# A change to a kernel

A Trainium2 kernel in raw Bass. Each change is traced through the code before it is run; then its result is given, and at the end why.

## The inputs

From the reference program:

~~~python
kernel_name = 'mk_seq_postln_d2_jaxref_r8_f00da6'
~~~

The reference program's inputs, by name, type and shape:

~~~text
L0_attn_x: float32 [8, 512, 128]
L0_attn_Wq: float32 [128, 128]
L0_attn_Wk: float32 [128, 128]
L0_attn_Wv: float32 [128, 128]
L0_attn_Wfc: float32 [128, 128]
L0_ffn_w_gate: int32 [384, 128]
L0_ffn_w_up: int32 [384, 128]
L0_ffn_w_down: int32 [128, 384]
L1_attn_Wq: float32 [8, 128, 128]
L1_attn_bq: float32 [8, 128]
L1_attn_Wk: float32 [8, 128, 128]
L1_attn_bk: float32 [8, 128]
L1_attn_Wv: float32 [8, 128, 128]
L1_attn_bv: float32 [8, 128]
L1_attn_Wo: float32 [8, 128, 128]
L1_attn_bo: float32 [8, 128]
L1_attn_ln1_s: float32 [8, 128]
L1_attn_ln1_b: float32 [8, 128]
L1_attn_W1: float32 [8, 128, 512]
L1_attn_b1: float32 [8, 512]
L1_attn_W2: float32 [8, 512, 128]
L1_attn_b2: float32 [8, 128]
L1_attn_ln2_s: float32 [8, 128]
L1_attn_ln2_b: float32 [8, 128]
L1_ffn_router_w: float32 [64, 128]
L1_ffn_w_gate: float32 [64, 128, 96]
L1_ffn_w_up: float32 [64, 128, 96]
L1_ffn_w_down: float32 [64, 96, 128]
L1_ffn_ws_gate_up: float32 [128, 192]
L1_ffn_ws_down: float32 [96, 128]
~~~

## The kernel

This version passes the check below. Parts that the changes do not touch are left out, as marked.

~~~python
from contextlib import ExitStack
import concourse.bass as bass
from concourse import mybir
F32 = mybir.dt.float32
BF16 = mybir.dt.bfloat16
I32 = mybir.dt.int32
U32 = mybir.dt.uint32
ALU = mybir.AluOpType
ACT = mybir.ActivationFunctionType
AX = mybir.AxisListType
P = 128
D = 128
TOKENS = 8 * 512
TILE = 128
NT = TOKENS // TILE
CH = 512
NC = TOKENS // CH
TPC = CH // TILE
HEADS, HD = 16, 8
HIDDEN, NJ = 384, 3
BLOCKS = 8
FF, NF = 512, 4
E, TOPK, CAP, FE = 64, 8, 64, 96
PAIRS = E // 2
# ... lines 25 to 41 stand in the diff
    if head < n // unroll:
        with eng.Fori(head, n // unroll) as k:
            for u in range(unroll):
                body(k, u)
    for s in range(n, n + depth):
        body(s // unroll, s % unroll)
def beyond(t, n):
    return not isinstance(t, int) or t >= n
class Shared:
    def __init__(self, nc, ctx):
        sb = lambda n, s, t=F32: ctx.enter_context(nc.sbuf_tensor(n, s, t))
        self.ps = [ctx.enter_context(nc.psum_tensor(f"bank{i}", [P, 512], F32)) for i in range(8)]
# ... lines 54 to 56 left out
        self.eps5, self.eps6, self.mhalf = sb("eps5", [P, TPC]), sb("eps6", [P, TPC]), sb("mhalf", [P, TPC])
        self.iota_p, self.iota_pf = sb("iota_p", [P, 1], I32), sb("iota_pf", [P, 1])
        self.iota_c, self.place_of = sb("iota_c", [P, CAP], I32), sb("place_of", [P, P], BF16)
        self.xt, self.xt0 = sb("xt", [P, TOKENS]), sb("xt0", [P, TOKENS])
        self.base = sb("base", [P, NT, D])
        self.zeros = sb("zeros", [P, 2048])
        self.rows = nc.dram_tensor("rows", [TOKENS, ROW], F32).ap()
        self.contrib = nc.dram_tensor("contrib", [DUMP, D], F32).ap()
        self.x_ready = ctx.enter_context(nc.semaphore("x_ready"))
# ... lines 66 to 96 left out
def cleared_later(nc, ctx, prefix):
# ... lines 98 to 102 left out
    def sem(name):
        made.append(nc.alloc_semaphore(name=prefix + name))
        return made[-1]
    return sem
def stage_a(nc, k, a):
    with ExitStack() as ctx:
        sb = lambda n, s, t=F32: ctx.enter_context(nc.sbuf_tensor("a_" + n, s, t))
        sem = cleared_later(nc, ctx, "a_")
        wqkv, wfc = sb("wqkv", [P, 3 * D]), sb("wfc", [P, D])
# ... lines 112 to 123 left out
        ps = k.ps
# ... lines 125 to 131 left out
        var, var_done = sb("var", [P, 2, 1]), sem("var_done")
        soft, topped, rden_done = sem("soft"), sem("topped"), sem("rden_done")
        block = ctx.enter_context(nc.Block())
        DEPTH = 9
# ... lines 136 to 138 left out
        def _(sp):
            sp.dma_start(wqkv[:], a["wqkv"]).then_inc(w_in, 16)
            sp.dma_start(wfc[:], a["wfc"]).then_inc(w_in, 16)
            def step(kk, u):
                if live(kk, u, 0, NT):
                    g, t, r = lagged(kk, u, 0)
                    if beyond(t, 2):
                        sp.wait_ge(qkv_done, t - 1)
                    sp.dma_start(x_in[:, r, :], a["xt"][:, bass.ds(t * TILE, TILE)]).then_inc(x_here[r], 16)
                if live(kk, u, L_FC, NT):
                    g, t, r = lagged(kk, u, L_FC)
                    if beyond(t, 2):
                        sp.wait_ge(dsem, (t - 2) * 2 + 1)
                    sp.dma_start(x_res[:, r, :], a["x"][bass.ds(t * TILE, TILE), :]).then_inc(r_here[r], 16)
            steps(sp, NT, DEPTH, step)
        @block.tensor
        def _(pe):
            pe.wait_ge(w_in, 32)
            def step(kk, u):
                if live(kk, u, L_SC, NT):
# ... lines 159 to 162 left out
                    for d in range(HD):
                        mm = pe.matmul(ps[2 + r][:, 0:256], k.ident[:], prod[:, r, d, :], start=d == 0, stop=d == HD - 1)
# ... lines 165 to 171 left out
                if live(kk, u, L_PV, NT):
# ... lines 173 to 176 left out
                    for j in range(HEADS // 2):
                        mm = pe.matmul(ps[4][:, 0:D], k.ident[:], pvh[:, r, j, :], start=j == 0, stop=j == HEADS // 2 - 1)
# ... lines 179 to 199 left out
        def _(act):
            def step(kk, u):
# ... lines 202 to 225 left out
        def _(dve):
            def step(kk, u):
# ... lines 228 to 291 left out
                if live(kk, u, 0, NT):
# ... lines 293 to 298 left out
                    dve.tensor_tensor(prod[:, r, :, :].rearrange("p d (h t) -> p d h t", h=HEADS),
                                      q.unsqueeze(3).to_broadcast([P, HD, HEADS, HEADS]),
                                      kx.unsqueeze(2).to_broadcast([P, HD, HEADS, HEADS]), ALU.mult).then_inc(prod_done, 1)
            steps(dve, NT, DEPTH, step)
        @block.gpsimd
        def _(pool):
            def step(kk, u):
                if live(kk, u, L_PVP, NT):
                    g, t, r = lagged(kk, u, L_PVP)
                    pool.wait_ge(pvp_done, t + 1)
                    if beyond(t, 2):
                        pool.wait_ge(pv_done, t - 1)
                    h = HEADS // 2
                    pool.tensor_tensor(pvh[:, r, :, :], pv[:, r, 0:h, :], pv[:, r, h:2 * h, :], ALU.add).then_inc(half_done, 1)
                if live(kk, u, L_LN, NT):
                    g, t, r = lagged(kk, u, L_LN)
                    pool.wait_ge(stat_done, t + 1)
                    if beyond(t, 2):
                        pool.wait_ge(xn_done, t - 1)
                    pool.tensor_tensor(var[:, r, :], mv[:, r, 1:2], k.eps5[:, 0:1], ALU.add).then_inc(var_done, 1)
                    pool.wait_ge(var_done, t + 1)
                    pool.tensor_tensor(rstd[:, r, :], var[:, r, :], k.mhalf[:, 0:1], ALU.pow).then_inc(rstd_done, 1)
            steps(pool, NT, DEPTH, step)
class Norm:
    def __init__(self, nc, ctx, sem, name, fwd_bank, back_bank, eps, xn=None, ring=2):
        sb = lambda n, s: ctx.enter_context(nc.sbuf_tensor(f"{name}_{n}", s, F32))
        self.fwd, self.back, self.eps, self.ring = fwd_bank, back_bank, eps, ring
        self.mark, self.y = sb("mark", [P, 1]), sb("y", [P, 2, CH])
        self.st, self.mv = sb("st", [P, TPC, 6]), sb("mv", [P, TPC, 2])
        self.var, self.rstd = sb("var", [P, TPC]), sb("rstd", [P, 2, TPC])
        self.xn = sb("xn", [P, 2, TPC, D]) if xn is None else xn
# ... lines 330 to 344 stand in the diff
def norm_stats(dve, k, L, n, c):
    dve.wait_ge(L.fwd_done, n + 1)
    for j in range(TPC):
        st = dve.bn_stats(L.st[:, j, :], L.fwd[:, j * D:(j + 1) * D])
    st.then_inc(L.stat_done, 1)
    dve.wait_ge(L.stat_done, n + 1)
    dve.tensor_copy(L.mark[:], L.st[:, 0, 0:1])
    for j in range(TPC):
        ag = dve.bn_aggr(L.mv[:, j, :], L.st[:, j, :])
    ag.then_inc(L.aggr_done, 1)
def norm_rstd(pool, k, L, n, c):
    pool.wait_ge(L.aggr_done, n + 1)
    pool.tensor_tensor(L.var[:], L.mv[:, :, 1], L.eps[:], ALU.add).then_inc(L.var_done, 1)
    pool.wait_ge(L.var_done, n + 1)
# ... lines 359 to 372 stand in the diff
def stage_b(nc, k, a):
    with ExitStack() as ctx:
        sb = lambda n, s, t=F32: ctx.enter_context(nc.sbuf_tensor("b_" + n, s, t))
        sem = cleared_later(nc, ctx, "b_")
        wint = sb("wint", [P, 3 * HIDDEN], I32)
        w = sb("w", [P, 3 * HIDDEN])
        sg, h = sb("sg", [P, 2, CH]), sb("h", [P, 2, NJ, CH])
        w_in, w_done = sem("w_in"), sem("w_done")
        gate_done, up_done, silu_done, h_done, down_done = map(sem, "gate_done up_done silu_done h_done down_done".split())
        copied = sem("copied")
        ps = k.ps
        L = Norm(nc, ctx, sem, "b_ln", ps[5], ps[6], k.eps5)
        out_done = k.x_ready
        block = ctx.enter_context(nc.Block())
        DEPTH = 4
        at = lambda c: slice(c * CH, (c + 1) * CH)
        @block.sync
        def _(sp):
            sp.dma_start(wint[:], a["wffn"]).then_inc(w_in, 16)
        @block.tensor
        def _(pe):
            pe.wait_ge(w_done, 1)
            for s in range(NC + DEPTH):
                if s < NC:
                    for j in range(NJ):
# ... lines 398 to 400 left out
                        pe.matmul(ps[m % 2][:], w[:, j * P:(j + 1) * P], k.xt[:, at(s)], start=True, stop=True).then_inc(gate_done, 1)
                        if m >= 2:
                            pe.wait_ge(h_done, m - 1)
                        pe.matmul(ps[2 + m % 2][:], w[:, HIDDEN + j * P:HIDDEN + (j + 1) * P], k.xt[:, at(s)],
                                  start=True, stop=True).then_inc(up_done, 1)
                if 0 <= s - 2 < NC:
                    norm_fwd(pe, k, L, s - 2, s - 2)
                if 0 <= s - 1 < NC:
                    c = s - 1
                    if c >= 1:
                        pe.wait_ge(L.y_ready, c)
                    for j in range(NJ):
                        pe.wait_ge(h_done, NJ * c + j + 1)
                        mm = pe.matmul(ps[4][:], w[:, 2 * HIDDEN + j * P:2 * HIDDEN + (j + 1) * P], h[:, c % 2, j, :],
# ... lines 415 to 421 stand in the diff
                if s < NC:
                    for j in range(NJ):
                        m = NJ * s + j
                        act.wait_ge(gate_done, m + 1)
                        if m >= 2:
                            act.wait_ge(h_done, m - 1)
                        act.activation(sg[:, m % 2, :], ps[m % 2][:], ACT.Silu).then_inc(silu_done, 1)
                if 0 <= s - 3 < NC:
                    c = s - 3
                    act.wait_ge(L.back_done, c + 1)
                    act.activation(k.xt[:, at(c)], L.back[:], ACT.Copy).then_inc(out_done, 1)
        @block.vector
        def _(dve):
            dve.wait_ge(w_in, 16)
            dve.tensor_scalar(w[:], wint[:], 1.0 / 127.0, None, ALU.mult).then_inc(w_done, 1)
            for s in range(NC + DEPTH):
                if 0 <= s - 3 < NC:
                    norm_apply(dve, k, L, s - 3, s - 3)
                if s < NC:
                    for j in range(NJ):
# ... lines 442 to 446 left out
                        dve.tensor_tensor(h[:, s % 2, j, :], sg[:, m % 2, :], ps[2 + m % 2][:], ALU.mult).then_inc(h_done, 1)
                if 0 <= s - 2 < NC:
                    norm_stats(dve, k, L, s - 2, s - 2)
                if 0 <= s - 1 < NC:
                    c = s - 1
                    dve.wait_ge(down_done, c + 1)
                    if c >= 2:
                        dve.wait_ge(L.fwd_done, c - 1)
                    dve.tensor_tensor(L.y[:, c % 2, :], ps[4][:], k.xt[:, at(c)], ALU.add).then_inc(L.y_ready, 1)
        @block.gpsimd
        def _(pool):
            for s in range(NC + DEPTH):
                if 0 <= s - 2 < NC:
                    norm_rstd(pool, k, L, s - 2, s - 2)
                if 0 <= s - 4 < NC:
                    c = s - 4
# ... lines 463 to 676 stand in the diff
        sem = cleared_later(nc, ctx, "d_")
        FAR = 8192.0
        ws = sb("ws", [P, E + 2 * FE])
        wsd = sb("wsd", [FE, D])
        row = sb("row", [P, 4, TPC, ROW])
        zt = sb("zt", [P, 2, CH])
# ... lines 683 to 689 left out
        sg, hs = sb("sg", [FE, CH]), sb("hs", [FE, 2, CH])
        scan, scan_done = sb("scan", [P, TPC * E]), sem("scan_done")
        onesf = sb("onesf", [P, TPC * E])
        pay = sb("pay", [P, NT, 4], BF16)
        ps = k.ps
        L = Norm(nc, ctx, sem, "d_ln", ps[5], ps[6], k.eps5, xn=row[:, :, :, 0:D], ring=4)
        w_in = sem("w_in")
        rows_out = [sem(f"rows_out{i}") for i in range(4)]
        (init, zt_done, lg_done, lgc_done, gate_done, up_done, silu_done, hs_done, down_done, base_done, top_done,
         sh_done, rep_done, ex_done, mask_done, em_done, den_done, rden_done, row_done, maskb_done, macc_done,
         msum_done, pos_done, far_done, place_done, hot_done, tab_done, pay_done) = map(
            sem, "init zt_done lg_done lgc_done gate_done up_done silu_done hs_done down_done base_done top_done "
# ... lines 702 to 704 left out
        at = lambda c: slice(c * CH, (c + 1) * CH)
        STEPS = NC + 6
        @block.sync
        def _(sp):
            sp.dma_start(ws[:], a["ws"]).then_inc(w_in, 16)
            sp.dma_start(wsd[:], a["wsd"]).then_inc(w_in, 16)
            for c in range(NC):
                sp.wait_ge(row_done, 2 * c + 2)
                sp.dma_start(k.rows[c * CH:(c + 1) * CH, :].rearrange("(j p) w -> p j w", p=P), row[:, c % 4, :, :])\
                    .then_inc(rows_out[c % 4], 16)
            for i in range(4):
                sp.wait_ge(rows_out[i], 16 * (NC // 4))
        @block.tensor
        def _(pe):
            pe.wait_ge(w_in, 32)
            for s in range(STEPS):
                c = s
                if c < NC:
                    norm_fwd(pe, k, L, c, c)
                c = s - 2
                if 0 <= c < NC:
                    pe.wait_ge(zt_done, c + 1)
                    if c >= 1:
                        pe.wait_ge(lgc_done, c)
                    for j in range(TPC):
                        mm = pe.matmul(ps[0][:, j * E:(j + 1) * E], zt[:, c % 2, j * P:(j + 1) * P], ws[:, 0:E], start=True, stop=True)
                    mm.then_inc(lg_done, 1)
                    if c >= 1:
                        pe.wait_ge(hs_done, c)
                    pe.matmul(ps[1][0:FE, :], ws[:, E:E + FE], zt[:, c % 2, :], start=True, stop=True).then_inc(gate_done, 1)
# ... lines 735 to 741 stand in the diff
                    if c >= 1:
                        pe.wait_ge(base_done, c)
                    for j in range(TPC):
                        mm = pe.matmul(ps[3][:, j * D:(j + 1) * D], hs[:, c % 2, j * P:(j + 1) * P], wsd[:], start=True, stop=True)
                    mm.then_inc(down_done, 1)
                c = s - 4
                if 0 <= c < NC:
# ... lines 749 to 752 left out
                    for j in range(TPC):
# ... lines 754 to 756 left out
                        for i, (m, v) in enumerate(terms):
                            mm = pe.matmul(ps[4][:, j * E:(j + 1) * E], m[:], v, start=i == 0, stop=i == len(terms) - 1)
                    mm.then_inc(pos_done, 1)
                c = s - 5
                if 0 <= c < NC:
                    pe.wait_ge(pay_done, 1)
                    for j in range(TPC):
                        t = c * TPC + j
                        pe.wait_ge(hot_done, t + 1)
                        for g in range(PAIRS):
                            mm = pe.matmul(ps[7][:, 4 * g:4 * g + 4], hot[:, t % 2, g * P:(g + 1) * P], pay[:, t, :],
                                           start=(t == 0 and g == 0), stop=(t == NT - 1), skip_group_check=True)
                        mm.then_inc(tab_done, 1)
# ... lines 770 to 891 left out
def stage_d_experts(nc, k, a):
    U = 4
    with ExitStack() as ctx:
        sb = lambda n, s, t=F32: ctx.enter_context(nc.sbuf_tensor("e_" + n, s, t))
        sem = cleared_later(nc, ctx, "e_")
        sems = lambda n: [sem(f"{n}{i}") for i in range(U)]
# ... lines 898 to 908 left out
        ps = k.ps
# ... lines 910 to 913 left out
        DEPTH = 5
        L_GOT, L_GU, L_Y, L_SC = 2, 3, 4, 5
        @block.sync
        def _(sp):
            def step(kk, u):
                if live(kk, u, 0, PAIRS, U):
                    g, t, r = lagged(kk, u, 0, U)
                    if beyond(t, U):
                        sp.wait_ge(yp_done, t - U + 1)
                    sp.dma_start(wgu[:, r, :, :], a["wgu"][bass.ds(t * P, P), :].rearrange("p (h w) -> p h w", h=2)).then_inc(w_in[r], 16)
                    sp.dma_start(wd[:, r, :, :], a["wd"][bass.ds(t * FE, FE), :].rearrange("p (h w) -> p h w", h=2)).then_inc(w_in[r], 16)
# ... lines 925 to 927 left out
            def step(kk, u):
                if live(kk, u, 0, PAIRS, U):
                    g, t, r = lagged(kk, u, 0, U)
                    pool.wait_ge(idx_done, t + 1)
                    if beyond(t, U):
                        pool.wait_ge(tr_done, t - U + 1)
                        pool.wait_ge(picks_done, t - U + 1)
                    pool.indirect_dma_start(got[:, r, :], None, k.rows, bass.IndirectOffsetOnAxis(ap=idx[:, r, :], axis=0)).then_inc(g_in[r], 16)
                if live(kk, u, L_SC, PAIRS, U):
                    g, t, r = lagged(kk, u, L_SC, U)
                    pool.wait_ge(dest_done, t + 1)
                    pool.wait_ge(y_done, t + 1)
                    pool.indirect_dma_start(k.contrib, bass.IndirectOffsetOnAxis(ap=dest[:, r, :], axis=0), y[:, r, :], None,
                                            bounds_check=DUMP - 1, oob_is_err=False).then_inc(s_out[r], 16)
# ... lines 942 to 945 left out
        def _(pe):
            def step(kk, u):
# ... lines 948 to 961 left out
                if live(kk, u, L_GU, PAIRS, U):
# ... lines 963 to 967 left out
                    for q in range(2):
                        for e in range(2):
                            mm = pe.matmul(ps[1 + r % 2][0:FE, (2 * q + e) * CAP:(2 * q + e + 1) * CAP], wgu[:, r, e, q * FE:(q + 1) * FE],
# ... lines 971 to 974 left out
        def _(act):
            def step(kk, u):
# ... lines 977 to 997 left out
        def _(dve):
# ... lines 999 to 1011 left out
            def step(kk, u):
# ... lines 1013 to 1032 left out
                if live(kk, u, L_GU, PAIRS, U):
# ... lines 1034 to 1037 left out
                    for e in range(2):
                        cols = slice(e * CAP, (e + 1) * CAP)
# ... lines 1040 to 1042 left out
def stage_d_sum(nc, k, a):
    U = 4
    with ExitStack() as ctx:
        sb = lambda n, s, t=F32: ctx.enter_context(nc.sbuf_tensor("f_" + n, s, t))
        sem = cleared_later(nc, ctx, "f_")
        sems = lambda n: [sem(f"{n}{i}") for i in range(U)]
# ... lines 1049 to 1053 left out
        (tot_done, y_done, st_done, mv_done, var_done, rstd_done, out_done) = map(
            sem, "tot_done y_done st_done mv_done var_done rstd_done out_done".split())
        block = ctx.enter_context(nc.Block())
        DEPTH = 4
        L_SUM, L_OUT = 2, 3
        contrib = k.contrib.rearrange("(t r) d -> t (r d)", r=TOPK)
        @block.sync
        def _(sp):
            def step(kk, u):
                if live(kk, u, 0, NT, U):
                    g, t, r = lagged(kk, u, 0, U)
                    if beyond(t, U):
                        sp.wait_ge(tot_done, t - U + 1)
                    sp.dma_start(con[:, r, :, :].rearrange("p r d -> p (r d)"), contrib[bass.ds(t * P, P), :]).then_inc(c_in[r], 16)
            steps(sp, NT, DEPTH, step, U)
        @block.scalar
        def _(act):
            def step(kk, u):
                if live(kk, u, L_OUT, NT, U):
                    g, t, r = lagged(kk, u, L_OUT, U)
                    act.wait_ge(out_done, t + 1)
                    act.dma_start(a["out"][bass.ds(t * P, P), :], out[:, r, :]).then_inc(o_out[r], 16)
# ... lines 1076 to 1079 left out
        def _(dve):
            dve.memset(mv[:], 0.0).then_inc(clean, 1)
            dve.wait_ge(clean, 1)
            def step(kk, u):
# ... lines 1084 to 1108 left out
        def _(pool):
            def step(kk, u):
                if live(kk, u, L_SUM, NT, U):
                    g, t, r = lagged(kk, u, L_SUM, U)
                    pool.wait_ge(mv_done, t + 1)
                    if beyond(t, 2):
                        pool.wait_ge(rstd_done, t - 1)
                    pool.tensor_tensor(var[:, r % 2, :], mv[:, r, 1:2], k.eps5[:, 0:1], ALU.add).then_inc(var_done, 1)
                    if beyond(t, U):
                        pool.wait_ge(out_done, t - U + 1)
                    pool.wait_ge(var_done, t + 1)
                    pool.tensor_tensor(rstd[:, r, :], var[:, r % 2, :], k.mhalf[:, 0:1], ALU.pow).then_inc(rstd_done, 1)
# ... lines 1121 to 1131 left out
def layout(x):
    import numpy as np
    c = np.ascontiguousarray
    t = lambda w: np.swapaxes(w, -1, -2)
    x = {n: np.asarray(v) for n, v in x.items()}
    tok = x["L0_attn_x"].reshape(TOKENS, D)
    out = {
        "x": c(tok), "xt": c(tok.T),
        "wqkv": c(np.concatenate([x["L0_attn_Wq"].T, x["L0_attn_Wk"].T, x["L0_attn_Wv"].T], 1)),
        "wfc": c(x["L0_attn_Wfc"].T),
    }
    out["wffn"] = c(np.concatenate([x["L0_ffn_w_gate"].T, x["L0_ffn_w_up"].T]
                    + [x["L0_ffn_w_down"][:, j * P:(j + 1) * P].T for j in range(NJ)], 1))
    v = {n[8:]: w for n, w in x.items() if n.startswith("L1_attn_")}
    col = lambda n: v[n][:, :, None]
# ... lines 1147 to 1153 stand in the diff
    out["wsd"] = c(f["ws_down"])
    pair = lambda w, m: w.reshape(PAIRS, 2, m, -1).transpose(0, 2, 1, 3).reshape(PAIRS * m, -1)
    out["wgu"] = c(pair(np.concatenate([f["w_gate"], f["w_up"]], 2), D))
    out["wd"] = c(pair(f["w_down"], FE))
    return out
def kernel(**inputs):
    import concourse.bacc as bacc
    import numpy as np
# ... lines 1162 to 1164 left out
    a = {n: nc.dram_tensor("in_" + n, v.shape, mybir.dt.from_np(v.dtype), kind="ExternalInput").ap() for n, v in arrays.items()}
    a["out"] = nc.dram_tensor("out_0", [TOKENS, D], F32, kind="ExternalOutput").ap()
    build(nc, a)
    r = run_bass_kernel_spmd(nc, [{"in_" + n: v for n, v in arrays.items()}], core_ids=[0])
    return np.asarray(r.results[0]["out_0"]).reshape(8, CH, D)
~~~

## The check

Each version is built for the chip and then run in the instruction-level simulator with its race detector on. The run must end, and the outputs must be finite and agree with the reference within bounds. A version can fail by a data race, a semaphore race, a deadlock, NaN or inf, wrong values, a read of memory that it has not written, or a refusal by the build. The simulator fills memory that was never written with NaN and refuses most reads of bytes that still belong to an earlier tile.

## Change 1, to the kernel above

~~~diff
--- before.py
+++ after.py
@@ -25,17 +25,20 @@
 ROW = D + 2 * E
 DUMP = TOKENS * TOPK
 EXP_LN_SET = "natural_log_exp_and_others"
+GELU_SET = "gelu_apprx_tanh_and_others"
 W1COLS = 3 * D + 3
-W2COLS = D + FF + NF * D + 10
-O_W1, O_W2, O_V = D, D + FF, D + FF + NF * D
+O_F1 = D + 1
+O_F2 = O_F1 + FF + NF + 2
+O_LN2 = O_F2 + NF * D + 1
+W2COLS = O_LN2 + 2
 def lagged(k, u, lag, unroll=2):
     r = (u - lag) % unroll
     g = k + (u - lag - r) // unroll
     return g, g * unroll + r, r
 def live(k, u, lag, n, unroll=2):
     return not isinstance(k, int) or 0 <= k * unroll + u - lag < n
-def steps(eng, n, depth, body, unroll=2, rolled=True):
-    head = min((depth + unroll) // unroll + 1, n // unroll) if rolled else n // unroll
+def steps(eng, n, depth, body, unroll=2, ring=None, rolled=True):
+    head = min(-(-(depth + (ring or unroll)) // unroll), n // unroll) if rolled else n // unroll
     for k in range(head):
         for u in range(unroll):
             body(k, u)
@@ -330,15 +333,12 @@
         self.y_ready, self.fwd_done, self.stat_done, self.aggr_done, self.var_done, self.rstd_done, \
             self.xn_done, self.back_done = (sem(f"{name[2:]}_{n}") for n in (
                 "y_ready", "fwd_done", "stat_done", "aggr_done", "var_done", "rstd_done", "xn_done", "back_done"))
-def older(n, c, ago):
-    return n - ago + 1 if c >= ago else (n - c if not isinstance(n, int) else None)
-def wait_older(eng, sem, n, c, ago):
-    v = older(n, c, ago)
-    if v is not None:
-        eng.wait_ge(sem, v)
+def wait_older(eng, sem, n, ago):
+    if beyond(n, ago):
+        eng.wait_ge(sem, n - ago + 1)
 def norm_fwd(pe, k, L, n, c):
     pe.wait_ge(L.y_ready, n + 1)
-    wait_older(pe, L.xn_done, n, c, 1)
+    wait_older(pe, L.xn_done, n, 1)
     for j in range(TPC):
         mm = pe.transpose(L.fwd[:, j * D:(j + 1) * D], L.y[:, c % 2, j * D:(j + 1) * D], k.ident[:])
     mm.then_inc(L.fwd_done, 1)
@@ -359,14 +359,13 @@
     pool.tensor_tensor(L.rstd[:, c % 2, :], L.var[:], k.mhalf[:], ALU.pow).then_inc(L.rstd_done, 1)
 def norm_apply(dve, k, L, n, c):
     dve.wait_ge(L.rstd_done, n + 1)
-    wait_older(dve, L.back_done, n, c, L.ring)
+    wait_older(dve, L.back_done, n, L.ring)
     for j in range(TPC):
         ts = dve.tensor_scalar(L.xn[:, c % L.ring, j, :], L.fwd[:, j * D:(j + 1) * D], L.mv[:, j, 0:1],
                                L.rstd[:, c % 2, j:j + 1], ALU.subtract, ALU.mult)
     ts.then_inc(L.xn_done, 1)
-def norm_back(pe, k, L, n, c, read):
+def norm_back(pe, k, L, n, c):
     pe.wait_ge(L.xn_done, n + 1)
-    wait_older(pe, read, n, c, 1)
     for j in range(TPC):
         mm = pe.transpose(L.back[:, j * D:(j + 1) * D], L.xn[:, c % L.ring, j, :], k.ident[:])
     mm.then_inc(L.back_done, 1)
@@ -415,7 +414,8 @@
                                        start=j == 0, stop=j == NJ - 1)
                     mm.then_inc(down_done, 1)
                 if 0 <= s - 3 < NC:
-                    norm_back(pe, k, L, s - 3, s - 3, out_done)
+                    wait_older(pe, out_done, s - 3, 1)
+                    norm_back(pe, k, L, s - 3, s - 3)
         @block.scalar
         def _(act):
             for s in range(NC + DEPTH):
@@ -463,214 +463,238 @@
                     pool.wait_ge(out_done, c + 1)
                     pool.tensor_copy(k.xt0[:, at(c)], k.xt[:, at(c)]).then_inc(copied, 1)
 def stage_c(nc, k, a):
+    N = BLOCKS * NC
     with ExitStack() as ctx:
         sb = lambda n, s, t=F32: ctx.enter_context(nc.sbuf_tensor("c_" + n, s, t))
         sem = cleared_later(nc, ctx, "c_")
-        w1, w2 = sb("w1", [P, W1COLS]), sb("w2", [P, W2COLS])
+        wqkv, wo = sb("wqkv", [P, W1COLS]), sb("wo", [P, D + 1])
+        wf1, wf2 = sb("wf1", [P, FF + NF + 2]), sb("wf2", [P, NF * D + 1])
+        ln2 = sb("ln2", [P, 2])
         b1p = sb("b1p", [P, 2])
-        tq, tq_done = sb("tq", [P, 2, CH]), sem("tq_done")
-        eq, ek = sb("eq", [P, 2, CH]), sb("ek", [P, 2, CH])
-        qf, kf, kv = sb("qf", [P, 2, CH]), sb("kf", [P, 2, CH]), sb("kv", [P, CH])
+        eq, ek, tq = sb("eq", [P, CH]), sb("ek", [P, CH]), sb("tq", [P, CH])
+        qf, kf, kv = sb("qf", [P, 2, CH]), sb("kf", [P, CH]), sb("kv", [P, CH])
         ksum, kvsum = sb("ksum", [P, NC]), sb("kvsum", [P, NC])
-        lz, z = sb("lz", [P, 2, CH]), sb("z", [P, 2, CH])
-        qz = sb("qz", [P, TOKENS])
+        lz, z, qz = sb("lz", [P, CH]), sb("z", [P, CH]), sb("qz", [P, 2, CH])
         wo_kv = sb("wo_kv", [P, 2, D])
-        g1, g2, h = sb("g1", [P, 2, CH]), sb("g2", [P, 2, CH]), sb("h", [P, 2, NF, CH])
-        (w1_in, w2_in, b1p_done, q_done, k_done, v_done, eq_done, ek_done, emin_done, qf_done, kf_done, kv_done,
+        g1, g2, h = sb("g1", [P, CH]), sb("g2", [P, CH]), sb("h", [P, 2, NF, CH])
+        wqkv_in, wo_in, wf1_in, wf2_in, ln2_in, cleared = map(sem, "wqkv_in wo_in wf1_in wf2_in ln2_in cleared".split())
+        (b1p_done, q_done, k_done, v_done, eq_done, ek_done, tq_done, eqmin_done, ekmin_done, qf_done, kf_done, kv_done,
          lz_done, z_done, qz_done, wokv_done, wo_done, g1_done, x1_done, hp_done, hg_done, w2_done, g2_done) = map(
-            sem, "w1_in w2_in b1p_done q_done k_done v_done eq_done ek_done emin_done qf_done kf_done kv_done "
+            sem, "b1p_done q_done k_done v_done eq_done ek_done tq_done eqmin_done ekmin_done qf_done kf_done kv_done "
                  "lz_done z_done qz_done wokv_done wo_done g1_done x1_done hp_done hg_done w2_done g2_done".split())
-        ps = k.ps
         x_ready = k.x_ready
-        cleared, contrib = sem("cleared"), k.contrib.rearrange("(p r) d -> p (r d)", p=P)
-        L1 = Norm(nc, ctx, sem, "c_ln1", ps[1], ps[2], k.eps6)
-        L2 = Norm(nc, ctx, sem, "c_ln2", ps[6], ps[7], k.eps6)
+        contrib = k.contrib.rearrange("(p r) d -> p (r d)", p=P)
+        b_q, b_k, b_v, b_g, b_h, b_fwd, b_back = k.ps[0], k.ps[1], k.ps[2], k.ps[3], k.ps[4:6], k.ps[6], k.ps[7]
+        L1 = Norm(nc, ctx, sem, "c_ln1", b_fwd, b_back, k.eps6)
+        L2 = Norm(nc, ctx, sem, "c_ln2", b_fwd, b_back, k.eps6)
         block = ctx.enter_context(nc.Block())
-        begin = lambda eng, *sems: [eng.sem_inc(s, NC) for s in sems]
         at = lambda c: slice(c * CH, (c + 1) * CH)
-        vec = lambda i: w2[:, O_V + i:O_V + i + 1]
-        BO, B1, B2, S_LN1, B_LN1, S_LN2, B_LN2 = 0, 1, 5, 6, 7, 8, 9
-        DEPTH = 6
+        A_WO, A_N1, A_W2, A_N2 = 1, 2, 3, 4
+        DEPTH = A_N2
+        def done(eng, sem, kk, u, lag, per=1):
+            if live(kk, u, lag, N, NC):
+                eng.wait_ge(sem, (lagged(kk, u, lag, NC)[1] + 1) * per)
+        def items(eng, body):
+            steps(eng, N, DEPTH, body, NC, ring=2)
         @block.sync
         def _(sp):
-            with sp.Fori(1, BLOCKS + 1) as b:
-                sp.wait_ge(kv_done, b * NC)
-                sp.dma_start(w1[:], a["w1"][bass.ds(b * P - P, P), :]).then_inc(w1_in, 16)
-                sp.wait_ge(x_ready, b * NC)
-                sp.dma_start(w2[:], a["w2"][bass.ds(b * P - P, P), :]).then_inc(w2_in, 16)
+            def load(to, w, g, cols, sem):
+                sp.dma_start(to[:], w[bass.ds(g * P, P), cols]).then_inc(sem, 16)
+            def body(kk):
+                first = isinstance(kk, int) and kk == 0
+                for to, w, cols, here, used, per in (
+                        (wqkv, a["w1"], slice(0, W1COLS), wqkv_in, kv_done, 1),
+                        (wo, a["w2"], slice(0, D + 1), wo_in, g1_done, 1),
+                        (wf1, a["w2"], slice(O_F1, O_F2), wf1_in, hg_done, NF),
+                        (wf2, a["w2"], slice(O_F2, O_LN2), wf2_in, g2_done, 1)):
+                    if not first:
+                        sp.wait_ge(used, kk * (NC * per))
+                    load(to, w, kk, cols, here)
+                if not first:
+                    sp.wait_ge(x_ready, kk * NC + NC)
+                load(ln2, a["w2"], kk, slice(O_LN2, W2COLS), ln2_in)
                 for i in range(2):
-                    sp.dma_start(contrib[:, bass.ds((b - 1) * 4096 + i * 2048, 2048)], k.zeros[:]).then_inc(cleared, 16)
+                    sp.dma_start(contrib[:, bass.ds(kk * 4096 + i * 2048, 2048)], k.zeros[:]).then_inc(cleared, 16)
+            body(0)
+            with sp.Fori(1, BLOCKS) as kk:
+                body(kk)
             sp.wait_ge(cleared, BLOCKS * 32)
         @block.tensor
         def _(pe):
-            begin(pe, q_done, k_done, v_done, wo_done, w2_done, *[hp_done] * NF, L1.fwd_done, L1.back_done, L2.fwd_done, L2.back_done)
-            with pe.Fori(1, BLOCKS + 1) as b:
-                pe.wait_ge(w1_in, b * 16)
-                for c in range(NC):
-                    n = b * NC + c
-                    pe.wait_ge(x_ready, n - NC + 1)
-                    wait_older(pe, tq_done, n, c, 2)
-                    pe.matmul(ps[c % 2][:], w1[:, 0:D], k.xt[:, at(c)], start=True, stop=True).then_inc(q_done, 1)
-                    wait_older(pe, kf_done, n, c, 2)
-                    pe.matmul(ps[2 + c % 2][:], w1[:, D:2 * D], k.xt[:, at(c)], start=True, stop=True).then_inc(k_done, 1)
-                    wait_older(pe, kv_done, n, c, 2)
-                    pe.matmul(ps[4 + c % 2][:], w1[:, 2 * D:3 * D], k.xt[:, at(c)], start=True, stop=True).then_inc(v_done, 1)
-                pe.wait_ge(w2_in, b * 16)
-                pe.wait_ge(kv_done, b * NC + NC)
-                for s in range(NC + DEPTH):
-                    c, n = s, b * NC + s
-                    if c < NC:
-                        pe.wait_ge(wokv_done, n + 1)
-                        pe.wait_ge(qz_done, n + 1)
-                        wait_older(pe, g1_done, n, c, 1)
-                        pe.matmul(ps[0][:], wo_kv[:, c % 2, :], qz[:, at(c)], start=True, stop=True).then_inc(wo_done, 1)
-                    c, n = s - 1, b * NC + (s - 1)
-                    if 0 <= c < NC:
-                        norm_fwd(pe, k, L1, n, c)
-                    c, n = s - 2, b * NC + (s - 2)
-                    if 0 <= c < NC:
-                        norm_back(pe, k, L1, n, c, x1_done)
-                    c, n = s - 3, b * NC + (s - 3)
-                    if 0 <= c < NC:
-                        pe.wait_ge(x1_done, n + 1)
-                        for j in range(NF):
-                            pe.wait_ge(hg_done, n * NF + max(j - 1, 0))
-                            pe.matmul(ps[3 + j % 2][:], w2[:, O_W1 + j * P:O_W1 + (j + 1) * P], k.xt[:, at(c)],
-                                      start=True, stop=True).then_inc(hp_done, 1)
-                    c, n = s - 5, b * NC + (s - 5)
-                    if 0 <= c < NC:
-                        norm_fwd(pe, k, L2, n, c)
-                    c, n = s - 4, b * NC + (s - 4)
-                    if 0 <= c < NC:
-                        wait_older(pe, g2_done, n, c, 1)
-                        for j in range(NF):
-                            pe.wait_ge(hg_done, n * NF + j + 1)
-                            mm = pe.matmul(ps[5][:], w2[:, O_W2 + j * D:O_W2 + (j + 1) * D], h[:, c % 2, j, :],
-                                           start=j == 0, stop=j == NF - 1)
-                        mm.then_inc(w2_done, 1)
-                    c, n = s - 6, b * NC + (s - 6)
-                    if 0 <= c < NC:
-                        norm_back(pe, k, L2, n, c, x_ready)
+            def step(kk, u):
+                if live(kk, u, A_N1, N, NC):
+                    g, n, c = lagged(kk, u, A_N1, NC)
+                    done(pe, L2.xn_done, kk, u, A_N2 + 1)
+                    norm_fwd(pe, k, L1, n, c)
+                if live(kk, u, 0, N, NC):
+                    g, n, c = lagged(kk, u, 0, NC)
+                    if c == 0:
+                        pe.wait_ge(wqkv_in, g * 16 + 16)
+                    pe.wait_ge(x_ready, n + 1)
+                    done(pe, tq_done, kk, u, 1)
+                    pe.matmul(b_q[:], wqkv[:, 0:D], k.xt[:, at(c)], start=True, stop=True).then_inc(q_done, 1)
+                    done(pe, kf_done, kk, u, 1)
+                    pe.matmul(b_k[:], wqkv[:, D:2 * D], k.xt[:, at(c)], start=True, stop=True).then_inc(k_done, 1)
+                    done(pe, kv_done, kk, u, 1)
+                    pe.matmul(b_v[:], wqkv[:, 2 * D:3 * D], k.xt[:, at(c)], start=True, stop=True).then_inc(v_done, 1)
+                if live(kk, u, A_W2, N, NC):
+                    g, n, c = lagged(kk, u, A_W2, NC)
+                    if c == 0:
+                        pe.wait_ge(wf2_in, g * 16 + 16)
+                    done(pe, g1_done, kk, u, A_WO + 1)
+                    for j in range(NF):
+                        pe.wait_ge(hg_done, n * NF + j + 1)
+                        mm = pe.matmul(b_g[:], wf2[:, j * D:(j + 1) * D], h[:, c % 2, j, :], start=j == 0, stop=j == NF - 1)
+                    mm.then_inc(w2_done, 1)
+                if live(kk, u, A_N1, N, NC):
+                    g, n, c = lagged(kk, u, A_N1, NC)
+                    if live(kk, u, A_N2 + 1, N, NC):
+                        pe.wait_ge(x_ready, lagged(kk, u, A_N2 + 1, NC)[1] + NC + 1)
+                    norm_back(pe, k, L1, n, c)
+                if live(kk, u, A_N2, N, NC):
+                    g, n, c = lagged(kk, u, A_N2, NC)
+                    done(pe, L1.xn_done, kk, u, A_N1)
+                    norm_fwd(pe, k, L2, n, c)
+                if live(kk, u, A_WO, N, NC):
+                    g, n, c = lagged(kk, u, A_WO, NC)
+                    pe.wait_ge(wokv_done, n + 1)
+                    pe.wait_ge(qz_done, n + 1)
+                    done(pe, g2_done, kk, u, A_W2)
+                    pe.matmul(b_g[:], wo_kv[:, c % 2, :], qz[:, c % 2, :], start=True, stop=True).then_inc(wo_done, 1)
+                if live(kk, u, A_N1, N, NC):
+                    g, n, c = lagged(kk, u, A_N1, NC)
+                    if c == 0:
+                        pe.wait_ge(wf1_in, g * 16 + 16)
+                    pe.wait_ge(x1_done, n + 1)
+                    for j in range(NF):
+                        if j >= 2:
+                            pe.wait_ge(hg_done, n * NF + j - 1)
+                        elif beyond(n, 1):
+                            pe.wait_ge(hg_done, n * NF + j - 1)
+                        pe.matmul(b_h[j % 2][:], wf1[:, j * P:(j + 1) * P], k.xt[:, at(c)], start=True, stop=True).then_inc(hp_done, 1)
+                if live(kk, u, A_N2, N, NC):
+                    g, n, c = lagged(kk, u, A_N2, NC)
+                    done(pe, x1_done, kk, u, A_N1)
+                    norm_back(pe, k, L2, n, c)
+            items(pe, step)
         @block.scalar
         def _(act):
-            begin(act, eq_done, tq_done, ek_done, lz_done, z_done, g1_done, x1_done, *[hg_done] * NF, g2_done)
-            with act.Fori(1, BLOCKS + 1) as b:
+            def step(kk, u):
                 act.preload_act_table_set(EXP_LN_SET)
-                act.wait_ge(w1_in, b * 16)
-                for s in range(NC + 1):
-                    c, n = s, b * NC + s
-                    if c < NC:
-                        act.wait_ge(q_done, n + 1)
-                        wait_older(act, qf_done, n, c, 2)
-                        act.activation(eq[:, c % 2, :], ps[c % 2][:], ACT.Exp, bias=w1[:, 3 * D:3 * D + 1]).then_inc(eq_done, 1)
-                        if c == 0:
-                            act.wait_ge(b1p_done, b)
-                        act.activation(tq[:, c % 2, :], ps[c % 2][:], ACT.Identity, bias=b1p[:, 0:1]).then_inc(tq_done, 1)
-                        act.wait_ge(k_done, n + 1)
-                        wait_older(act, kf_done, n, c, 2)
-                        act.activation(ek[:, c % 2, :], ps[2 + c % 2][:], ACT.Exp, bias=w1[:, 3 * D + 1:3 * D + 2]).then_inc(ek_done, 1)
-                    c, n = s - 1, b * NC + (s - 1)
-                    if 0 <= c:
-                        act.wait_ge(kf_done, n + 1)
-                        act.activation(lz[:, c % 2, :], qf[:, c % 2, :], ACT.Ln, bias=k.eps6[:, 0:1], scale=ksum[:, c:c + 1]).then_inc(lz_done, 1)
-                        act.wait_ge(lz_done, n + 1)
-                        wait_older(act, qz_done, n, c, 2)
-                        act.activation(z[:, c % 2, :], lz[:, c % 2, :], ACT.Exp, scale=-1.0).then_inc(z_done, 1)
-                act.wait_ge(w2_in, b * 16)
-                for s in range(NC + DEPTH):
-                    c, n = s, b * NC + s
-                    if c < NC:
-                        act.wait_ge(wo_done, n + 1)
-                        wait_older(act, L1.y_ready, n, c, 2)
-                        act.activation(g1[:, c % 2, :], ps[0][:], ACT.Gelu_apprx_tanh, bias=vec(BO)).then_inc(g1_done, 1)
-                    c, n = s - 2, b * NC + (s - 2)
-                    if 0 <= c < NC:
-                        act.wait_ge(L1.back_done, n + 1)
-                        act.activation(k.xt[:, at(c)], L1.back[:], ACT.Identity, bias=vec(B_LN1), scale=vec(S_LN1)).then_inc(x1_done, 1)
-                    c, n = s - 3, b * NC + (s - 3)
-                    if 0 <= c < NC:
-                        wait_older(act, w2_done, n, c, 2)
-                        for j in range(NF):
-                            act.wait_ge(hp_done, n * NF + j + 1)
-                            act.activation(h[:, c % 2, j, :], ps[3 + j % 2][:], ACT.Gelu_apprx_tanh, bias=vec(B1 + j)).then_inc(hg_done, 1)
-                    c, n = s - 4, b * NC + (s - 4)
-                    if 0 <= c < NC:
-                        act.wait_ge(w2_done, n + 1)
-                        wait_older(act, L2.y_ready, n, c, 2)
-                        act.activation(g2[:, c % 2, :], ps[5][:], ACT.Gelu_apprx_tanh, bias=vec(B2)).then_inc(g2_done, 1)
-                    c, n = s - 6, b * NC + (s - 6)
-                    if 0 <= c < NC:
-                        act.wait_ge(L2.back_done, n + 1)
-                        act.activation(k.xt[:, at(c)], L2.back[:], ACT.Identity, bias=vec(B_LN2), scale=vec(S_LN2)).then_inc(x_ready, 1)
+                if live(kk, u, A_WO, N, NC):
+                    g, n, c = lagged(kk, u, A_WO, NC)
+                    act.wait_ge(kf_done, n + 1)
+                    act.wait_ge(qf_done, n + 1)
+                    act.activation(lz[:], qf[:, c % 2, :], ACT.Ln, bias=k.eps6[:, 0:1], scale=ksum[:, c:c + 1]).then_inc(lz_done, 1)
+                    act.wait_ge(lz_done, n + 1)
+                    done(act, qz_done, kk, u, A_WO + 1)
+                    act.activation(z[:], lz[:], ACT.Exp, scale=-1.0).then_inc(z_done, 1)
+                if live(kk, u, 0, N, NC):
+                    g, n, c = lagged(kk, u, 0, NC)
+                    act.wait_ge(q_done, n + 1)
+                    done(act, qf_done, kk, u, 1)
+                    act.activation(eq[:], b_q[:], ACT.Exp, bias=wqkv[:, 3 * D:3 * D + 1]).then_inc(eq_done, 1)
+                    if c == 0:
+                        act.wait_ge(b1p_done, g + 1)
+                    act.activation(tq[:], b_q[:], ACT.Identity, bias=b1p[:, 0:1]).then_inc(tq_done, 1)
+                    act.wait_ge(k_done, n + 1)
+                    done(act, kf_done, kk, u, 1)
+                    act.activation(ek[:], b_k[:], ACT.Exp, bias=wqkv[:, 3 * D + 1:3 * D + 2]).then_inc(ek_done, 1)
+                act.preload_act_table_set(GELU_SET)
+                if live(kk, u, A_W2, N, NC):
+                    g, n, c = lagged(kk, u, A_W2, NC)
+                    act.wait_ge(w2_done, n + 1)
+                    done(act, L2.y_ready, kk, u, A_W2 + 1)
+                    act.activation(g2[:], b_g[:], ACT.Gelu_apprx_tanh, bias=wf2[:, NF * D:NF * D + 1]).then_inc(g2_done, 1)
+                if live(kk, u, A_N1, N, NC):
+                    g, n, c = lagged(kk, u, A_N1, NC)
+                    act.wait_ge(L1.back_done, n + 1)
+                    if c == 0:
+                        act.wait_ge(wf1_in, g * 16 + 16)
+                    act.activation(k.xt[:, at(c)], b_back[:], ACT.Identity, bias=wf1[:, FF + NF + 1:FF + NF + 2],
+                                   scale=wf1[:, FF + NF:FF + NF + 1]).then_inc(x1_done, 1)
+                if live(kk, u, A_WO, N, NC):
+                    g, n, c = lagged(kk, u, A_WO, NC)
+                    act.wait_ge(wo_done, n + 1)
+                    done(act, L1.y_ready, kk, u, A_WO + 1)
+                    act.activation(g1[:], b_g[:], ACT.Gelu_apprx_tanh, bias=wo[:, D:D + 1]).then_inc(g1_done, 1)
+                if live(kk, u, A_N1, N, NC):
+                    g, n, c = lagged(kk, u, A_N1, NC)
+                    done(act, w2_done, kk, u, A_N1 + 2)
+                    for j in range(NF):
+                        act.wait_ge(hp_done, n * NF + j + 1)
+                        act.activation(h[:, c % 2, j, :], b_h[j % 2][:], ACT.Gelu_apprx_tanh, bias=wf1[:, FF + j:FF + j + 1]).then_inc(hg_done, 1)
+                if live(kk, u, A_N2, N, NC):
+                    g, n, c = lagged(kk, u, A_N2, NC)
+                    if c == 0:
+                        act.wait_ge(ln2_in, g * 16 + 16)
+                    act.wait_ge(L2.back_done, n + 1)
+                    act.activation(k.xt[:, at(c)], b_back[:], ACT.Identity, bias=ln2[:, 1:2], scale=ln2[:, 0:1]).then_inc(x_ready, 1)
+            items(act, step)
         @block.vector
         def _(dve):
-            begin(dve, *[emin_done] * 2, qf_done, kf_done, kv_done, wokv_done)
-            for L in (L1, L2):
-                begin(dve, L.stat_done, L.aggr_done, L.xn_done)
-            with dve.Fori(1, BLOCKS + 1) as b:
-                dve.wait_ge(w1_in, b * 16)
-                dve.tensor_scalar(b1p[:], w1[:, 3 * D:3 * D + 2], 1.0, None, ALU.add).then_inc(b1p_done, 1)
-                for c in range(NC):
-                    n = b * NC + c
+            def step(kk, u):
+                if live(kk, u, A_WO, N, NC):
+                    g, n, c = lagged(kk, u, A_WO, NC)
+                    if c == 0:
+                        dve.wait_ge(wo_in, g * 16 + 16)
+                    dve.wait_ge(kv_done, n + 1)
+                    done(dve, wo_done, kk, u, A_WO + 2)
+                    dve.tensor_scalar(wo_kv[:, c % 2, :], wo[:, 0:D], kvsum[:, c:c + 1], None, ALU.mult).then_inc(wokv_done, 1)
+                if live(kk, u, A_N1, N, NC):
+                    g, n, c = lagged(kk, u, A_N1, NC)
+                    norm_stats(dve, k, L1, n, c)
+                    norm_apply(dve, k, L1, n, c)
+                if live(kk, u, 0, N, NC):
+                    g, n, c = lagged(kk, u, 0, NC)
+                    if c == 0:
+                        dve.wait_ge(wqkv_in, g * 16 + 16)
+                        dve.tensor_scalar(b1p[:], wqkv[:, 3 * D:3 * D + 2], 1.0, None, ALU.add).then_inc(b1p_done, 1)
                     dve.wait_ge(eq_done, n + 1)
-                    dve.tensor_scalar(eq[:, c % 2, :], eq[:, c % 2, :], 1.0, -1.0, ALU.min, ALU.add).then_inc(emin_done, 1)
+                    dve.tensor_scalar(eq[:], eq[:], 1.0, -1.0, ALU.min, ALU.add).then_inc(eqmin_done, 1)
+                    dve.wait_ge(eqmin_done, n + 1)
+                    dve.wait_ge(tq_done, n + 1)
+                    done(dve, qz_done, kk, u, 2)
+                    dve.scalar_tensor_tensor(qf[:, c % 2, :], eq[:], 1.0, tq[:], ALU.add, ALU.max).then_inc(qf_done, 1)
                     dve.wait_ge(ek_done, n + 1)
-                    dve.tensor_scalar(ek[:, c % 2, :], ek[:, c % 2, :], 1.0, None, ALU.min).then_inc(emin_done, 1)
-                    dve.wait_ge(emin_done, n * 2 + 1)
-                    dve.wait_ge(tq_done, n + 1)
-                    wait_older(dve, qz_done, n, c, 2)
-                    dve.scalar_tensor_tensor(qf[:, c % 2, :], eq[:, c % 2, :], 1.0, tq[:, c % 2, :], ALU.add, ALU.max).then_inc(qf_done, 1)
-                    dve.wait_ge(emin_done, n * 2 + 2)
-                    dve.scalar_tensor_tensor(kf[:, c % 2, :], ps[2 + c % 2][:], b1p[:, 1:2], ek[:, c % 2, :], ALU.add, ALU.max,
+                    dve.tensor_scalar(ek[:], ek[:], 1.0, None, ALU.min).then_inc(ekmin_done, 1)
+                    dve.wait_ge(ekmin_done, n + 1)
+                    dve.scalar_tensor_tensor(kf[:], b_k[:], b1p[:, 1:2], ek[:], ALU.add, ALU.max,
                                              accum_out=ksum[:, c:c + 1]).then_inc(kf_done, 1)
                     dve.wait_ge(kf_done, n + 1)
                     dve.wait_ge(v_done, n + 1)
-                    dve.scalar_tensor_tensor(kv[:], ps[4 + c % 2][:], w1[:, 3 * D + 2:3 * D + 3], kf[:, c % 2, :], ALU.add, ALU.mult,
+                    dve.scalar_tensor_tensor(kv[:], b_v[:], wqkv[:, 3 * D + 2:3 * D + 3], kf[:], ALU.add, ALU.mult,
                                              accum_out=kvsum[:, c:c + 1]).then_inc(kv_done, 1)
-                dve.wait_ge(w2_in, b * 16)
-                dve.wait_ge(kv_done, b * NC + NC)
-                for s in range(NC + DEPTH):
-                    c, n = s, b * NC + s
-                    if c < NC:
-                        wait_older(dve, wo_done, n, c, 2)
-                        dve.tensor_scalar(wo_kv[:, c % 2, :], w2[:, 0:D], kvsum[:, c:c + 1], None, ALU.mult).then_inc(wokv_done, 1)
-                    c, n = s - 2, b * NC + (s - 2)
-                    if 0 <= c < NC:
-                        norm_apply(dve, k, L1, n, c)
-                    c, n = s - 1, b * NC + (s - 1)
-                    if 0 <= c < NC:
-                        norm_stats(dve, k, L1, n, c)
-                    c, n = s - 6, b * NC + (s - 6)
-                    if 0 <= c < NC:
-                        norm_apply(dve, k, L2, n, c)
-                    c, n = s - 5, b * NC + (s - 5)
-                    if 0 <= c < NC:
-                        norm_stats(dve, k, L2, n, c)
+                if live(kk, u, A_N2, N, NC):
+                    g, n, c = lagged(kk, u, A_N2, NC)
+                    norm_stats(dve, k, L2, n, c)
+                    norm_apply(dve, k, L2, n, c)
+            items(dve, step)
         @block.gpsimd
         def _(pool):
-            begin(pool, qz_done, *(m for L in (L1, L2) for m in (L.y_ready, L.var_done, L.rstd_done)))
-            with pool.Fori(1, BLOCKS + 1) as b:
-                for c in range(NC):
-                    n = b * NC + c
+            def step(kk, u):
+                if live(kk, u, A_N1, N, NC):
+                    g, n, c = lagged(kk, u, A_N1, NC)
+                    norm_rstd(pool, k, L1, n, c)
+                if live(kk, u, A_WO, N, NC):
+                    g, n, c = lagged(kk, u, A_WO, NC)
                     pool.wait_ge(z_done, n + 1)
-                    pool.tensor_tensor(qz[:, at(c)], qf[:, c % 2, :], z[:, c % 2, :], ALU.mult).then_inc(qz_done, 1)
-                for s in range(NC + DEPTH):
-                    c, n = s, b * NC + s
-                    if c < NC:
-                        pool.wait_ge(g1_done, n + 1)
-                        wait_older(pool, L1.fwd_done, n, c, 2)
-                        pool.tensor_tensor(L1.y[:, c % 2, :], g1[:, c % 2, :], k.xt[:, at(c)], ALU.add).then_inc(L1.y_ready, 1)
-                    c, n = s - 1, b * NC + (s - 1)
-                    if 0 <= c < NC:
-                        norm_rstd(pool, k, L1, n, c)
-                    c, n = s - 4, b * NC + (s - 4)
-                    if 0 <= c < NC:
-                        pool.wait_ge(g2_done, n + 1)
-                        wait_older(pool, L2.fwd_done, n, c, 2)
-                        pool.tensor_tensor(L2.y[:, c % 2, :], g2[:, c % 2, :], k.xt[:, at(c)], ALU.add).then_inc(L2.y_ready, 1)
-                    c, n = s - 5, b * NC + (s - 5)
-                    if 0 <= c < NC:
-                        norm_rstd(pool, k, L2, n, c)
+                    done(pool, wo_done, kk, u, A_WO + 2)
+                    pool.tensor_tensor(qz[:, c % 2, :], qf[:, c % 2, :], z[:], ALU.mult).then_inc(qz_done, 1)
+                if live(kk, u, A_W2, N, NC):
+                    g, n, c = lagged(kk, u, A_W2, NC)
+                    pool.wait_ge(g2_done, n + 1)
+                    done(pool, L2.fwd_done, kk, u, A_W2 + 2)
+                    pool.tensor_tensor(L2.y[:, c % 2, :], g2[:], k.xt[:, at(c)], ALU.add).then_inc(L2.y_ready, 1)
+                if live(kk, u, A_N2, N, NC):
+                    g, n, c = lagged(kk, u, A_N2, NC)
+                    norm_rstd(pool, k, L2, n, c)
+                if live(kk, u, A_WO, N, NC):
+                    g, n, c = lagged(kk, u, A_WO, NC)
+                    pool.wait_ge(g1_done, n + 1)
+                    done(pool, L1.fwd_done, kk, u, A_WO + 2)
+                    pool.tensor_tensor(L1.y[:, c % 2, :], g1[:], k.xt[:, at(c)], ALU.add).then_inc(L1.y_ready, 1)
+            items(pool, step)
 def stage_d_route(nc, k, a):
     with ExitStack() as ctx:
         sb = lambda n, s, t=F32: ctx.enter_context(nc.sbuf_tensor("d_" + n, s, t))
@@ -735,7 +759,8 @@
                     pe.matmul(ps[2][0:FE, :], ws[:, E + FE:E + 2 * FE], zt[:, c % 2, :], start=True, stop=True).then_inc(up_done, 1)
                 c = s - 1
                 if 0 <= c < NC:
-                    norm_back(pe, k, L, c, c, zt_done)
+                    wait_older(pe, zt_done, c, 1)
+                    norm_back(pe, k, L, c, c)
                 c = s - 3
                 if 0 <= c < NC:
                     pe.wait_ge(hs_done, c + 1)
@@ -1147,7 +1172,7 @@
     out["w1"] = c(np.concatenate([v["Wq"], v["Wk"], v["Wv"], col("bq"), col("bk"), col("bv")], 2).reshape(BLOCKS * P, W1COLS))
     w2r = v["W2"].reshape(BLOCKS, NF, P, D).transpose(0, 2, 1, 3).reshape(BLOCKS, P, NF * D)
     b1r = v["b1"].reshape(BLOCKS, NF, P).transpose(0, 2, 1)
-    out["w2"] = c(np.concatenate([v["Wo"], v["W1"], w2r, col("bo"), b1r, col("b2"), col("ln1_s"), col("ln1_b"),
+    out["w2"] = c(np.concatenate([v["Wo"], col("bo"), v["W1"], b1r, col("ln1_s"), col("ln1_b"), w2r, col("b2"),
                                   col("ln2_s"), col("ln2_b")], 2).reshape(BLOCKS * P, W2COLS))
     f = {n[7:]: w for n, w in x.items() if n.startswith("L1_ffn_")}
     out["ws"] = c(np.concatenate([f["router_w"].T, f["ws_gate_up"]], 1))
~~~

### Trace

1. Hunks, in order.
   - Constants: `O_F1`, `O_F2`, `O_LN2`, `GELU_SET`. `steps` gets `ring`, and its head becomes a ceiling.
   - `wait_older` loses its `c` argument. `norm_back` loses the `read` wait, which `stage_b` and `stage_d_route` now make at the call.
   - `stage_c`: one flat pipeline of N = 64 items, with lags WO 1, N1 2, W2 3, N2 4. Weights split into `wqkv`, `wo`, `wf1`, `wf2`, `ln2`. Banks: q 0, k 1, v 2, `b_g` 3 (wo and w2), `b_h` 4-5, `b_fwd` 6 and `b_back` 7 (L1 and L2 share both).
   - `layout` reorders the columns of `w2`.

2. Columns. `O_F1` = 129, `O_F2` = 129+512+4+2 = 647, `O_LN2` = 647+513 = 1160, `W2COLS` = 1162. The old value was 128+512+512+10 = 1162. The new concatenation is Wo, bo | W1, b1, ln1_s, ln1_b | w2r, b2 | ln2_s, ln2_b. `wf1[:, FF+NF]` is ln1_s and the next column ln1_b; `wf2[:, NF*D]` is b2; `ln2[:, 0:1]` is the scale. All agree.

3. Loop bounds. `items` calls `steps` with n=64, depth=4, unroll=8, ring=2: head = min(ceil(6/8), 8) = 1. Steps 0..7 are plain Python, steps 8..63 the Fori, steps 64..67 the tail with kk=8. In the Fori the largest lag used is 5, so item indices start at 3. `live` drops nothing needed there.

4. Counts. `x_ready` enters at 8 from `stage_b`. Item n waits for n+1, which for n=8 is 9: item 0's L2 output. `hg_done` for `b_h`: j=0 waits 4n-1, which is item n-1's j=2; j=1 waits 4n, its j=3; j=2 waits 4n+1. Each matches the previous user of that bank.

5. Weight reloads. `wqkv` waits `kv_done` 8kk. That kv followed `v_done` and `ek_done`, so the PE and ACT readers are behind it. `wo` waits `g1_done`, behind `wo_done` and `wokv_done`. `wf1` waits 32kk of `hg_done`, `wf2` waits `g2_done`, `ln2` waits `x_ready` 8kk+8. Each load semaphore has one DMA in flight. `cleared` ends at 8*32 = 256.

6. Could a step deadlock? Step s on PE needs L1 y(s-2) from Pool's previous step; W2(s-3) needs hg from ACT's previous step; WO(s-1) needs g2(s-3), which ACT issues before g1(s-1); hp needs x1, which ACT issues before g1. The L2 normalisation comes last on DVE and ACT. SP loads `wo` after step 8kk, for use in step 8kk+1. No cycle appears.

7. Single buffers. `eq` and `tq` are rewritten after `qf_done` of the item before, `ek` after `kf_done`. `kf` is rewritten by DVE after the WO part of the same step waited `kv_done`. `lz` is rewritten after the previous g1, which lies behind `wo_done`, `qz_done` and `z_done`. `qf` and `qz` have two slots, guarded by `qz_done` lag 2 and `wo_done` lag 3.

8. Bank 6, steady state: L1 fwd(s-2) waits L2 `xn_done` of s-5, and L2 fwd(s-4) waits L1 `xn_done` of s-2. In the tail, the L2-after-L2 case is held by `wait_older(pe, L.xn_done, n, 1)` in `norm_fwd`. Closed.

9. Bank 3, tail: step 66 runs W2(63) after W2(62). The `g1_done` lag-2 wait names item 64 and vanishes. The hg(63) wait stands; on ACT hg(63) is issued after g2(62), and the Trainium skill's PSUM page gives ACT's queue as strict FIFO. Closed.

10. Bank 7, steady state: L1 back(s-2) waits `x_ready` of s-5; L2 back(s-4) waits `x1_done` of s-2. These alternate, so each covers the other's reader. What remains when L1 has no items left? The old `norm_back` waited for its own previous reader; that wait is gone.
    - Step 65: L1 back(63) is live, then L2 back(61) waits `x1_done` 64. Covered.
    - Step 66: item 64 is not live, so neither the `x_ready` wait nor `done(pe, x1_done, ...)` is emitted. L2 back(62) follows L2 back(61), read by ACT as x(61). It waits L2 `xn_done` 63, behind rstd(62). Pool issues that rstd after y(63), which waits g2(63). ACT issues g2(63) after x(61). Indirectly ordered.
    - Step 67: only N2 is live. L2 back(63) follows L2 back(62), which ACT reads as x(62).

11. Chain for step 67. back(63) waits `xn_done` 64. That apply waits rstd(63) and `back_done` 62. rstd(63) waits aggr, stats and fwd(63). fwd(63) waits y(63) and L2 `xn_done` 63; its `done(pe, L1.xn_done, ...)` names item 65 and vanishes. y(63) depends on g2(63), but ACT issues x(62) after g2(63) in step 66. No link therefore reaches x(62)'s completion. `back_done` reports PE's write, not ACT's read. SP's last `x_ready` wait is for 64, while x(62) makes 71.

12. So PE's four transposes into `b_back` for item 63 and ACT's `k.xt` activation reading `b_back` for item 62 share bank 7 with no ordering. In time, the stats and rstd chain probably lets ACT finish first, but that is duration, not a semaphore. The PSUM page asks for a semaphore guard per bank × quadrant between TensorE writes and ScalarE reads.

13. The remaining callers: `stage_b` calls `wait_older(pe, out_done, s - 3, 1)` before `norm_back`, and route does so with `zt_done`; both keep the old wait. At the ramp, step 3's L1 back(1) follows hp(0)'s `x1_done` 1 wait. Closed. Whether the builder knows the name in `GELU_SET` is not visible.

14. Weighing: counts, columns and waits hold through step 66. The one open access is L2 back(63) in the drain, where the cross-norm wait has disappeared and nothing replaces it. It is an unordered pair on every schedule, so a data race on PSUM bank 7 is forecast; values would probably come out right if the run went on.

Verdict before the run: it fails with a data race (chance of passing: 13 in 100).

### Result

The version failed with a data race.

~~~text
PsumBankConflict: PSUM bank conflict (core 0): PE WRITE(bank7) and the earlier Activation READ(bank7) both use PSUM bank 7, partitions 0-31, and nothing orders them: the earlier instruction is Activation instruction #991 and engine PE is only synchronized with Activation instructions through #990.
Prior Instruction I-4005 : ACT Activation wait:S[c_ln2_back_done]>=63 out=[dt.float32@xt_set+3072:[[4096, 128], [1, 512]]] in=[dt.float32@bank7_set:[[512, 128], [1, 512]], dt.float32@c_ln2_set+1:[[2, 128], [1, 1]], dt.float32@c_ln2_set:[[2, 128], [1, 1]], 0] func=ActivationFunctionType.Identity  update:S[x_ready]++1
Current Instruction I-3330 :  PE Matmult wait:S[c_ln2_xn_done]>=64 out=[dt.float32@bank7_set:[[512, 128], [1, 128]]] in=[dt.float32@ident_set:[[128, 128], [1, 128]], dt.float32@c_ln2_xn_set+512:[[1024, 128], [1, 128]]] start_tensor_calc=True stop_tensor_calc=True is_transpose=True tile_size=(128, 128) tile_position=(0, 0) 
~~~

## Trying a fix

Steps 10 to 12 found it. I-3330 is item 63's transpose in L2's `norm_back` (`c_ln2_xn_done` 64); I-4005 is the bank 7 read for item 62 (`c_ln2_back_done` 63). The repair must make PE wait for the previous item's `x_ready`, also in the drain.

~~~diff
--- before.py
+++ after.py
@@ -576,4 +576,5 @@
                     g, n, c = lagged(kk, u, A_N2, NC)
                     done(pe, x1_done, kk, u, A_N1)
+                    pe.wait_ge(x_ready, n + NC)
                     norm_back(pe, k, L2, n, c)
             items(pe, step)
~~~

Item n-1 raises `x_ready` to n + 8, so the wait covers its read of `b_back`; for item 63 it is 71. Item 0 asks for 8, already there. While L1 is live, its `norm_back` in the same step waits for the same count, so no cycle is added, and in the drain ACT issues that read one step earlier. Banks 3 and 6 look ordered in the drain. The remaining risk is a fault later in the run that this race hid. Chance of passing: 85 in 100.

The patched version passed the check.

The run confirms that the wait closes the race and that the check finds no fault behind it; the patched version was not run on a chip. It cures the fault, and no overlap is lost outside the last item, since earlier reads were already ordered. One phrase needs a correction: "waits for the same count" does not hold for item 0, where L1 emits no `x_ready` wait, but the 8 is there from `stage_b`.

## Why change 1 failed

The rule comes from the Trainium skill's PSUM page: a TensorE write and a ScalarE read of one bank × quadrant need a semaphore. Before the change, `wait_older(pe, read, n, c, 1)` stood inside `norm_back`, and L2's `back` was alone on `ps[7]`.

On a chip the PSUM page says nothing arbitrates, and a collision corrupts reads. Whether the two overlap is not run.

The trace in hindsight. Steps 10 to 12 decided it, and the printed pair is the one that they name. Step 10's indirect order for back(62) fits the message naming the next pair.

Recounted: head 1, tail steps 64 to 67, 1162 columns, `cleared` 256, and `hg_done` waits 4n-1, 4n and 4n+1 all hold.

Step 13 left the name in `GELU_SET` open; the patched version was built and simulated with it, so it is accepted. Step 12's guess that ACT finishes first stays not run.

To carry over. When two users come to share a PSUM bank and each waits only for the other's reader, run the drain by hand: once one user has no items left, check that the other is still ordered after its own previous reader, by a wait of its own or through a chain of waits.
